# A change to a kernel

A Trainium2 kernel in raw Bass. Each change is traced through the code before it is run; then its result is given, and at the end why.

## The inputs

From the reference program:

~~~python
kernel_name = 'mk_cond_resid_d2_seqx_r2_f672d7'
_drawn_inputs = setup_inputs
def setup_inputs(seed: int=0):
    np.random.seed(seed)
    _w = jnp.asarray
    def _rec_inputs():
        import jax
        import jax.numpy as jnp
        _rk = jax.random.key(seed)
        x = -0.000125 + 0.9999 * jax.random.normal(jax.random.fold_in(_rk, 1), (16, 512, 512), jnp.float32)
        _lenS = 512 - jax.random.randint(jax.random.fold_in(_rk, 7), (16,), 0, max(1, 512 // 4) + 1, jnp.int32)
        _lenS2 = 512 - jax.random.randint(jax.random.fold_in(_rk, 8), (16,), 0, max(1, 512 // 4) + 1, jnp.int32)
        cond_1024 = -0.00493535 + 1.00056 * jax.random.normal(jax.random.fold_in(_rk, 11), (16, 512), jnp.float32)
        return (x, cond_1024)
    x, cond_1024 = _rec_inputs()
    def _L0_cond_setup():
        import jax, jax.numpy as jnp
        import numpy as np
        import math
        N, T, D, H = (64, 256, 512, 512)
        key = jax.random.key(seed)
        k1, k2, k3, k4 = jax.random.split(key, 4)
        x = jax.random.normal(k1, (N, T, D), dtype=jnp.float32)
        h0 = jax.random.normal(k2, (N, H), dtype=jnp.float32)
        Wx = jax.random.normal(k3, (D, 4 * H), dtype=jnp.float32) / math.sqrt(D)
        Wh = jax.random.normal(k4, (H, 4 * H), dtype=jnp.float32) / math.sqrt(H)
        b = jnp.zeros((4 * H,), dtype=jnp.float32)
        return {'x': x, 'h0': h0, 'Wx': Wx, 'Wh': Wh, 'b': b}
    _L0_cond_all = _L0_cond_setup()
    _L0_cond_in = {k: v for k, v in _L0_cond_all.items() if k in ('Wx', 'Wh', 'b')}
    del _L0_cond_all
    def _L1_cond_setup():
        import jax, jax.numpy as jnp
        import numpy as np
        N, T, D, H = (128, 256, 512, 512)
        key = jax.random.key(seed)
        k1, k2, k3, k4 = jax.random.split(key, 4)
        x = jax.random.normal(k1, (N, T, D), dtype=jnp.float32)
        h0 = jax.random.normal(k2, (N, H), dtype=jnp.float32)
        Wx = jax.random.normal(k3, (D, H), dtype=jnp.float32) / np.sqrt(D)
        Wh = jax.random.normal(k4, (H, H), dtype=jnp.float32) / np.sqrt(H)
        b = jnp.zeros((H,), dtype=jnp.float32)
        return {'x': x, 'h0': h0, 'Wx': Wx, 'Wh': Wh, 'b': b}
    _L1_cond_all = _L1_cond_setup()
    _L1_cond_in = {k: v for k, v in _L1_cond_all.items() if k in ('Wx', 'Wh', 'b')}
    del _L1_cond_all
    return {'x': x, 'cond_1024': cond_1024, 'L0_cond_Wx': _L0_cond_in['Wx'], 'L0_cond_Wh': _L0_cond_in['Wh'], 'L0_cond_b': _L0_cond_in['b'], 'L1_cond_Wx': _L1_cond_in['Wx'], 'L1_cond_Wh': _L1_cond_in['Wh'], 'L1_cond_b': _L1_cond_in['b']}
def setup_inputs(seed=0):
    import zlib
    import numpy as np
    out = dict(_drawn_inputs(seed))
    spreads = {'L0_cond_b': (0.0, 0.1), 'L1_cond_b': (0.0, 0.1)}
    factors = {}
    for name, (base, spread) in spreads.items():
        noise = np.random.default_rng([zlib.crc32(name.encode()), seed]).standard_normal(out[name].shape)
        drawn = base * np.exp(spread * noise) if base else spread * noise
        out[name] = jnp.asarray(drawn.astype(out[name].dtype))
    for name, factor in factors.items():
        out[name] = (out[name] * factor).astype(out[name].dtype)
    return out
~~~

## The kernel

This version passes the check below.

~~~python
from contextlib import ExitStack
import numpy as np
import concourse.bass as bass
from concourse import mybir
BATCH, STEPS, DIM = 16, 512, 512
P = 128
SUB = DIM // P
QUADS, QUAD = 4, 32
GATES = 4
HALVES = 2
SUBH = SUB // HALVES
BLOCKS = GATES * SUB
BLOCKSH = BLOCKS // HALVES
COLS, COLSH = BLOCKS * QUAD, BLOCKSH * QUAD
COLS1 = SUB * QUAD
CHUNK = 16
CHUNKS = STEPS // CHUNK
GROUP = 8
GROUPS = STEPS // GROUP
PAIR = 2
PAIRS = STEPS // PAIR
SPAN = 2 * PAIR
SPANS, PER_CHUNK = STEPS // SPAN, CHUNK // SPAN
UNITS_OF_PART = (0, 4, 7, 11, 14)
SLOTS = SPAN * SPANS - 5
Y0_PAIRS = 4
LAG = 4
H_SCALE = 2.0 ** 15
CELL = SUB * BATCH
CELLH = CELL // HALVES
fp32, fp16, i32 = mybir.dt.float32, mybir.dt.float16, mybir.dt.int32
ALU = mybir.AluOpType
ACT = mybir.ActivationFunctionType
def residual_lstm_rnn(nc, xT, h0T, wx0, wh0, b0, wx1, wh1, b1, yT):
    with ExitStack() as ctx:
        def sb(name, shape, dt=fp32):
            return ctx.enter_context(nc.sbuf_tensor(name, shape, dt))
        def pb(name):
            return ctx.enter_context(nc.psum_tensor(name, [P, 512], fp32))
        def sem(name):
            return ctx.enter_context(nc.semaphore(name))
        wx0_sb = sb("wx0_sb", [P, SUB, QUADS, COLS])
        wh0_sb = sb("wh0_sb", [P, SUB, QUADS, COLS])
        wx1_sb = sb("wx1_sb", [P, SUB, QUADS, COLS1])
        wh1_sb = sb("wh1_sb", [P, SUB, QUADS, COLS1])
        wh0_part = [sb(f"wh0_part{i}", [P, SUB, QUADS, COLS], fp16) for i in range(2)]
        wh1_parts = sb("wh1_parts", [P, SUB, QUADS, SUB, 2, QUAD], fp16)
        wx0_sums = sb("wx0_sums", [P, 4, SUBH, QUADS, COLSH])
        b0_sb, b1_sb = sb("b0_sb", [P, COLS]), sb("b1_sb", [P, COLS1])
        b0_diff = sb("b0_diff", [P, COLSH])
        zeros = sb("zeros", [P, 512], fp16)
        largest_slice, largest_slice1 = sb("largest_slice", [P, SUB]), sb("largest_slice1", [P, SUB])
        largest = [sb(f"largest{l}", [P, 1]) for l in range(2)]
        largest_all = [sb(f"largest_all{l}", [P, 1]) for l in range(2)]
        power = [sb(f"power{l}", [P, 1]) for l in range(2)]
        w_scale = [sb(f"w_scale{l}", [P, 1]) for l in range(2)]
        unscale = [sb(f"unscale{l}", [P, 1]) for l in range(2)]
        partition = sb("partition", [P, 1], i32)
        odd = sb("odd", [P, 1], i32)
        mask, mask_half = sb("mask", [P, PAIR]), sb("mask_half", [P, PAIR])
        mask_scaled = [sb(f"mask_scaled{l}", [P, PAIR]) for l in range(2)]
        h_first = sb("h_first", [P, SUB, 2 * BATCH])
        h0_parts = sb("h0_parts", [P, SUB, 2 * BATCH], fp16)
        h1_parts = sb("h1_parts", [P, SUB, 2 * BATCH], fp16)
        x_sb = sb("x_sb", [P, 2, SUB, CHUNK, BATCH])
        x_sums = sb("x_sums", [P, 2, 4, SUBH, PER_CHUNK, PAIR * BATCH])
        v_sb = sb("v_sb", [P, COLSH])
        c22_sb = [sb(f"c22_sb{i}", [P, COLSH]) for i in range(2)]
        y0 = sb("y0", [P, Y0_PAIRS, SUB, PAIR, BATCH])
        y1 = sb("y1", [P, 2, SUB, GROUP, BATCH])
        turned0 = sb("turned0", [P, HALVES, BLOCKSH, 2 * BATCH])
        gates_cell = sb("gates_cell", [P, HALVES, GATES + 1, CELLH])
        uv = sb("uv", [P, HALVES, 2, CELLH])
        o_scaled = sb("o_scaled", [P, HALVES, CELLH])
        h0_full = sb("h0_full", [P, CELL])
        pre0_sb, tanh_c_sb = sb("pre0_sb", [P, BLOCKSH * BATCH]), sb("tanh_c_sb", [P, CELLH])
        rec1_low, rec1_sum = sb("rec1_low", [P, SUB, QUAD]), sb("rec1_sum", [P, SUB, QUAD])
        turned1 = sb("turned1", [P, SUB, 2 * BATCH])
        pre1 = sb("pre1", [P, CELL])
        h1_full = sb("h1_full", [P, CELL])
        rec0_first_ps, rec0_second_ps = [pb(f"rec0_first_ps{parity}") for parity in range(2)], pb("rec0_second_ps")
        in0_ps, c1_ps = [pb(f"in0_ps{i}") for i in range(2)], pb("c1_ps")
        rnn_ps, gate_ps = pb("rnn_ps"), pb("gate_ps")
        rec1_ps = rnn_ps[:, 0:2 * COLS1]
        rec1_by_part = rec1_ps.rearrange("p (b w c) -> p b w c", w=2, c=QUAD)
        in1_ps = [rnn_ps[:, (i + 2) * COLS1:(i + 3) * COLS1] for i in range(2)]
        pre0 = [gate_ps[:, 0:BLOCKSH * BATCH], pre0_sb[:, :]]
        z_ps, v_ps = ([in0_ps[i][:, lo:lo + COLSH] for i in range(2)] for lo in (0, COLSH))
        c11_ps, c12_ps = c1_ps[:, 0:COLSH], c1_ps[:, COLSH:COLS]
        tanh_c = [gate_ps[:, BLOCKSH * BATCH:BLOCKSH * BATCH + CELLH], tanh_c_sb[:, :]]
        wx0_in = [sem(f"wx0_in{k}") for k in range(SUB)]
        wh0_in = [sem(f"wh0_in{k}") for k in range(SUB)]
        wh1_in, wx1_in, b0_in, b1_in, h_in = (sem(n) for n in ("wh1_in", "wx1_in", "b0_in", "b1_in", "h_in"))
        x_in = [sem(f"x_in{i}") for i in range(2)]
        y1_out = [sem(f"y1_out{i}") for i in range(2)]
        zeroed, h_zeroed, cell_zeroed, numbered = sem("zeroed"), sem("h_zeroed"), sem("cell_zeroed"), sem("numbered")
        banks_begun, b0_doubled, wh0_doubled, wx0_doubled = (
            sem("banks_begun"), sem("b0_doubled"), sem("wh0_doubled"), sem("wx0_doubled"))
        prep, largest_done, reduced, masked, scaled = (
            sem("prep"), sem("largest_done"), sem("reduced"), sem("masked"), sem("scaled"))
        w_high, w_low = sem("w_high"), sem("w_low")
        def sem_by_half(name):
            return [sem(f"{name}_{half}") for half in range(HALVES)]
        wx0_summed, x_summed, b0_diff_done = sem("wx0_summed"), sem("x_summed"), sem("b0_diff_done")
        first_biased, first_done = sem("first_biased"), sem("first_done")
        slot_done, z_biased, v_biased, c11_begun = sem("slot_done"), sem("z_biased"), sem("v_biased"), sem("c11_begun")
        v_copied, c12_begun, c22_done = sem("v_copied"), sem("c12_begun"), sem("c22_done")
        seed0_done = sem_by_half("seed0_done")
        rec0_done, turned0_done, pre0_done = (sem_by_half(n) for n in ("rec0_done", "turned0_done", "pre0_done"))
        gates_done, uv_done, cell_done = (sem_by_half(n) for n in ("gates_done", "uv_done", "cell_done"))
        o_scaled_done, tanh_c_done = sem_by_half("o_scaled_done"), sem_by_half("tanh_c_done")
        h0_full_done, h0_ready = sem_by_half("h0_full_done"), sem_by_half("h0_ready")
        y0_done = sem("y0_done")
        in1_biased, in1_done, seed1_done = sem("in1_biased"), sem("in1_done"), sem("seed1_done")
        rec1_done, turned1_done, pre1_done = sem("rec1_done"), sem("turned1_done"), sem("pre1_done")
        rec1_copied, rec1_summed = sem("rec1_copied"), sem("rec1_summed")
        h1_full_done, h1_high, h1_ready, y1_done = (
            sem("h1_full_done"), sem("h1_high"), sem("h1_ready"), sem("y1_done"))
        def rec0_ps(t, half):
            return (rec0_second_ps if half else rec0_first_ps[t % 2])[:, 0:COLSH]
        def slots_until(t):
            return min(t, SLOTS - 1) + 2
        def loads(v):
            return 16 * (v // 2 + 1)
        def g_columns(tile):
            return tile.rearrange("p q (h c) -> p (q h) c", h=HALVES)[:, :, COLSH - SUBH * QUAD:COLSH]
        END = STEPS + LAG + 1
        block = ctx.enter_context(nc.Block())
        @block.sync
        def _(sp):
            sp.dma_start(b0_sb[:, :], b0).then_inc(b0_in, 16)
            for k in range(SUB):
                sp.dma_start(wh0_sb[:, k], wh0[:, k]).then_inc(wh0_in[k], 16)
            sp.dma_start(x_sb[:, 0], xT[0]).then_inc(x_in[0], 16)
            sp.dma_start(b1_sb[:, :], b1).then_inc(b1_in, 16)
            sp.wait_ge(h_zeroed, 1)
            sp.dma_start(h_first[:, :, 0:BATCH], h0T).then_inc(h_in, 16)
            for k in range(SUB):
                sp.dma_start(wx0_sb[:, k], wx0[:, k]).then_inc(wx0_in[k], 16)
            sp.dma_start(wh1_sb[:, :], wh1).then_inc(wh1_in, 16)
            sp.dma_start(wx1_sb[:, :], wx1).then_inc(wx1_in, 16)
            sp.dma_start(x_sb[:, 1], xT[1]).then_inc(x_in[1], 16)
            for t in range(LAG + 1, END):
                v = t // CHUNK
                if t % CHUNK == 0 and v + 1 < CHUNKS:
                    sp.wait_ge(y0_done, t)
                    sp.wait_ge(slot_done, slots_until(t - 6))
                    sp.dma_start(x_sb[:, (v + 1) % 2], xT[v + 1]).then_inc(x_in[(v + 1) % 2], 16)
                s = t - LAG - 1
                if s % GROUP == GROUP - 1:
                    slot = s // GROUP % 2
                    sp.wait_ge(y1_done, s + 1)
                    sp.dma_start(yT[s // GROUP], y1[:, slot]).then_inc(y1_out[slot], 16)
            for slot in range(2):
                sp.wait_ge(y1_out[slot], 16 * GROUPS // 2)
        @block.gpsimd
        def _(pool):
            nc.gpsimd.memset(zeros[:, :], 0.0).then_inc(zeroed, 1)
            nc.gpsimd.memset(h_first[:, :, :], 0.0).then_inc(h_zeroed, 1)
            nc.gpsimd.memset(gates_cell[:, :, GATES], 0.0).then_inc(cell_zeroed, 1)
            nc.gpsimd.iota(partition[:, :], [[0, 1]], 0, 1).then_inc(numbered, 1)
            def reduce_largest(l):
                pool.wait_ge(largest_done, l + 1)
                nc.gpsimd.partition_all_reduce(largest_all[l][:, :], largest[l][:, :], P,
                                               bass.bass_isa.ReduceOp.max).then_inc(reduced, 1)
            def sum_x(v, i):
                x = x_sb[:, v % 2].rearrange("p k (g r t) n -> p r k g (t n)", g=PER_CHUNK, r=2)
                a11, a12, a21, a22 = x[:, 0, 0:SUBH], x[:, 0, SUBH:SUB], x[:, 1, 0:SUBH], x[:, 1, SUBH:SUB]
                sums = x_sums[:, v % 2]
                if i == 0:
                    pool.wait_ge(x_in[v % 2], loads(v))
                    if v >= 2:
                        pool.wait_ge(slot_done, slots_until((v - 1) * CHUNK - 6))
                if i in (1, 3):
                    pool.wait_ge(x_summed, 4 * v + i)
                out, one, op, other = ((sums[:, 0], a21, ALU.add, a22), (sums[:, 1], sums[:, 0], ALU.subtract, a11),
                                       (sums[:, 2], a11, ALU.subtract, a21), (sums[:, 3], a12, ALU.subtract, sums[:, 1]))[i]
                nc.gpsimd.tensor_tensor(out, one, other, op).then_inc(x_summed, 1)
            def sum_wx0(i):
                b11, b12 = wx0_sb[:, 0:SUBH, :, 0:COLSH], wx0_sb[:, 0:SUBH, :, COLSH:COLS]
                b21, b22 = wx0_sb[:, SUBH:SUB, :, 0:COLSH], wx0_sb[:, SUBH:SUB, :, COLSH:COLS]
                if i < 2:
                    pool.wait_ge(wx0_doubled, SUBH * (i + 1))
                if i in (1, 3):
                    pool.wait_ge(wx0_summed, i)
                one, other = ((b12, b11), (b22, wx0_sums[:, 0]), (b22, b12), (b21, wx0_sums[:, 1]))[i]
                nc.gpsimd.tensor_tensor(wx0_sums[:, i], one, other, ALU.subtract).then_inc(wx0_summed, 1)
            pool.wait_ge(b0_doubled, 1)
            nc.gpsimd.tensor_tensor(b0_diff[:, :], b0_sb[:, COLSH:COLS], b0_sb[:, 0:COLSH], ALU.subtract).then_inc(b0_diff_done, 1)
            for i in range(4):
                sum_x(0, i)
            reduce_largest(0)
            for i in range(4):
                sum_wx0(i)
            reduce_largest(1)
            for t in range(STEPS):
                v, c = divmod(t, CHUNK)
                if 3 <= c < 7 and v + 1 < CHUNKS:
                    pool.wait_ge(rec0_done[0], t + 1)
                    sum_x(v + 1, c - 3)
        @block.tensor
        def _(pe):
            def tiles(out, states, weights):
                for q in range(QUADS):
                    last = nc.tensor.matmul(out[QUAD * q:QUAD * (q + 1)], states, weights(q), start=False, stop=True,
                                            tile_position=(0, QUAD * q), skip_group_check=True)
                return last
            def begin_banks():
                pe.wait_ge(zeroed, 1)
                for bank in (*in0_ps, c1_ps, rnn_ps, *rec0_first_ps, rec0_second_ps):
                    for q in range(QUADS):
                        last = nc.tensor.matmul(bank[QUAD * q:QUAD * (q + 1), :], zeros[:, 0:2 * BATCH], zeros[:, :],
                                                start=True, stop=True, tile_position=(0, QUAD * q))
                last.then_inc(banks_begun, 1)
            def x_pair(g, second, k):
                v, c = divmod(SPAN * g, CHUNK)
                c += PAIR if second else 0
                return x_sb[:, v % 2, k, c:c + PAIR].rearrange("p t n -> p (t n)")
            def x_sum(g, i, k):
                return x_sums[:, g // PER_CHUNK % 2, i, k, g % PER_CHUNK]
            def wx0_block(k_half, half):
                return lambda k, q: wx0_sb[:, k_half * SUBH + k, q, half * COLSH:(half + 1) * COLSH]
            def wx0_sum(i):
                return lambda k, q: wx0_sums[:, i, k, q]
            def sums_ready(g, i):
                pe.wait_ge(x_summed, 4 * (g // PER_CHUNK) + i + 1)
                if g == 1:
                    pe.wait_ge(wx0_summed, i + 1)
            def first_span():
                pe.wait_ge(x_in[0], 16)
                pe.wait_ge(first_biased, 1)
                for k_half in range(HALVES):
                    for n, (out, second, half) in enumerate(((c11_ps, 0, 0), (c12_ps, 0, 1), (z_ps[0], 1, 0), (v_ps[0], 1, 1))):
                        for k in range(SUBH):
                            if n == 0:
                                pe.wait_ge(wx0_doubled, k_half * SUBH + k + 1)
                            last = tiles(out, x_pair(0, second, k_half * SUBH + k),
                                         lambda q: wx0_block(k_half, half)(k, q))
                last.then_inc(first_done, 1)
            def units(g, first, end):
                z = z_ps[g % 2]
                products = (
                    (z, lambda k: x_pair(g, 0, k), wx0_block(0, 0)),
                    (v_ps[g % 2], lambda k: x_sum(g, 0, k), wx0_sum(0)),
                    (z, lambda k: x_sum(g, 1, k), wx0_sum(1)),
                    (c11_ps, lambda k: x_pair(g, 0, SUBH + k), wx0_block(1, 0)),
                    (z, lambda k: x_sum(g, 2, k), wx0_sum(2)),
                    (c12_ps, lambda k: x_sum(g, 3, k), wx0_block(1, 1)),
                    (z, lambda k: x_pair(g, 1, SUBH + k), wx0_sum(3)),
                )
                sum_of = {1: 0, 2: 1, 4: 2, 5: 3}
                for u in range(first, end):
                    j, k = divmod(u, 2)
                    if k == 0:
                        if j == 0 and g % PER_CHUNK == 0:
                            pe.wait_ge(x_in[g // PER_CHUNK % 2], loads(g // PER_CHUNK))
                        if j in sum_of:
                            sums_ready(g, sum_of[j])
                    out, states, weights = products[j]
                    last = tiles(out, states(k), lambda q: weights(k, q))
                last.then_inc(slot_done, 1)
            def first_recurrent0():
                for half in range(HALVES):
                    pe.wait_ge(seed0_done[half], 1)
                    for k in range(SUB):
                        last = tiles(rec0_ps(0, half), h_first[:, k],
                                     lambda q: wh0_sb[:, k, q, half * COLSH:(half + 1) * COLSH])
                    last.then_inc(rec0_done[half], 1)
            def recurrent0(t):
                def group(half, k, part):
                    cols = slice(half * COLSH, (half + 1) * COLSH)
                    return tiles(rec0_ps(t, half), h0_parts[:, k], lambda q: wh0_part[part][:, k, q, cols])
                pe.wait_ge(seed0_done[0], t + 1)
                pe.wait_ge(h0_ready[0], t)
                for k in range(SUBH):
                    for part in range(2):
                        group(0, k, part)
                pe.wait_ge(seed0_done[1], t + 1)
                group(1, 0, 0)
                pe.wait_ge(h0_ready[1], t)
                for k in range(SUBH, SUB):
                    for part in range(2):
                        last = group(0, k, part)
                last.then_inc(rec0_done[0], 1)
                for k in range(SUB):
                    for part in range(0 if k else 1, 2):
                        last = group(1, k, part)
                last.then_inc(rec0_done[1], 1)
            def input1(r, half):
                pe.wait_ge(in1_biased, r + 1)
                pe.wait_ge(y0_done, PAIR * (r + 1))
                for k in (range(SUB - 1, SUB) if half else range(SUB - 1)):
                    last = tiles(in1_ps[r % 2], y0[:, r % Y0_PAIRS, k].rearrange("p t n -> p (t n)"), lambda q: wx1_sb[:, k, q])
                if half == HALVES - 1:
                    last.then_inc(in1_done, 1)
            def recurrent1(s):
                if s:
                    pe.wait_ge(h1_ready, s)
                for k in range(SUB):
                    if s:
                        last = tiles(rec1_ps, h1_parts[:, k], lambda q: wh1_parts[:, k, q].rearrange("p b w c -> p (b w c)"))
                    else:
                        last = tiles(rec1_by_part[:, :, 0], h_first[:, k], lambda q: wh1_sb[:, k, q])
                last.then_inc(rec1_done, 1)
            begin_banks()
            first_span()
            units(1, 0, 2)
            for t in range(STEPS + LAG):
                if t == 0:
                    pe.wait_ge(h_in, 16)
                    pe.wait_ge(wh0_doubled, SUB)
                    first_recurrent0()
                    pe.wait_ge(seed0_done[0], 2)
                    pe.wait_ge(c11_begun, 1)
                    units(1, 2, UNITS_OF_PART[2])
                elif t < STEPS:
                    if t == 1:
                        pe.wait_ge(w_low, 1)
                    recurrent0(t)
                    if t < SLOTS:
                        g, part = divmod(t + 5, SPAN)
                        pe.wait_ge(seed0_done[0], t + 2)
                        if part == 0:
                            pe.wait_ge(z_biased, g - 1)
                        elif part == 1:
                            pe.wait_ge(c11_begun, g)
                        elif part == 2:
                            pe.wait_ge(c12_begun, g)
                        else:
                            pe.wait_ge(c22_done, g)
                            if g + 1 < SPANS:
                                pe.wait_ge(v_biased, g)
                        units(g, UNITS_OF_PART[part], UNITS_OF_PART[part + 1])
                s = t - LAG
                if s >= 0:
                    pe.wait_ge(seed1_done, s + 1)
                    if s % 2 and s // 2 + 2 < PAIRS:
                        pe.wait_ge(in1_biased, s // 2 + 3)
                if 2 <= t < STEPS:
                    if t == 2:
                        pe.wait_ge(wx1_in, 16)
                    r, half = divmod(t - 2, PAIR)
                    input1(r, half)
                elif t == STEPS:
                    for half in range(HALVES):
                        input1(PAIRS - 1, half)
                if s == 0:
                    pe.wait_ge(wh1_in, 16)
                    recurrent1(0)
                elif s > 0:
                    if s == 1:
                        pe.wait_ge(w_low, 2)
                    recurrent1(s)
        @block.vector
        def _(dve):
            def abs_max(out, in_):
                return nc.vector.tensor_reduce(out, in_, mybir.AxisListType.X, ALU.max, apply_absolute_value=True)
            def flat(tile):
                return tile.rearrange("p q c -> p (q c)")
            for k in range(SUB):
                dve.wait_ge(wh0_doubled, k + 1)
                last = abs_max(largest_slice[:, k:k + 1], flat(wh0_sb[:, k]))
            last.then_inc(prep, 1)
            dve.wait_ge(prep, 1)
            abs_max(largest[0][:, :], largest_slice[:, :]).then_inc(largest_done, 1)
            dve.wait_ge(numbered, 1)
            nc.vector.tensor_scalar(odd[:, :], partition[:, :], 4, 1, ALU.logical_shift_right,
                                    ALU.bitwise_and).then_inc(prep, 1)
            dve.wait_ge(prep, 2)
            nc.vector.tensor_copy(mask[:, 1:2], odd[:, :]).then_inc(prep, 1)
            dve.wait_ge(prep, 3)
            nc.vector.tensor_scalar(mask[:, 0:1], mask[:, 1:2], -1.0, 1.0, ALU.mult, ALU.add).then_inc(masked, 1)
            def find_scale(l, done):
                dve.wait_ge(reduced, l + 1)
                nc.vector.tensor_scalar(largest_all[l][:, :], largest_all[l][:, :], 2.0 ** -90, None,
                                        ALU.max).then_inc(prep, 1)
                dve.wait_ge(prep, done + 1)
                nc.vector.tensor_scalar(power[l][:, :].bitcast(i32), largest_all[l][:, :].bitcast(i32), 0x7F800000, None,
                                        ALU.bitwise_and).then_inc(prep, 1)
                dve.wait_ge(prep, done + 2)
                nc.vector.tensor_scalar(w_scale[l][:, :].bitcast(i32), power[l][:, :].bitcast(i32), -1.0,
                                        float((2 * 127 + 14) << 23), ALU.mult, ALU.add).then_inc(prep, 1)
                dve.wait_ge(prep, done + 3)
                dve.wait_ge(masked, 1)
                nc.vector.tensor_scalar(mask_scaled[l][:, :], mask[:, :], w_scale[l][:, :], H_SCALE / (l + 1), ALU.mult, ALU.mult)
                if l == 1:
                    nc.vector.tensor_scalar(mask_half[:, :], mask[:, :], 0.5, None, ALU.mult)
                nc.vector.tensor_scalar(unscale[l][:, :], power[l][:, :], (0.5 if l == 0 else 1.0) * 2.0 ** -14 / H_SCALE, None,
                                        ALU.mult).then_inc(scaled, 1)
                dve.wait_ge(scaled, l + 1)
                return done + 3
            def low_part(w32, l, high, low, high_done):
                dve.wait_ge(w_high, high_done)
                return nc.vector.scalar_tensor_tensor(low, w32, w_scale[l][:, :], high, ALU.mult, ALU.subtract)
            done = find_scale(0, 3)
            for k in range(SUB):
                for q in range(QUADS):
                    last = low_part(wh0_sb[:, k, q], 0, wh0_part[0][:, k, q], wh0_part[1][:, k, q], k * QUADS + q + 1)
            last.then_inc(w_low, 1)
            def rnn_largest():
                dve.wait_ge(wh1_in, 16)
                for k in range(SUB):
                    last = abs_max(largest_slice1[:, k:k + 1], flat(wh1_sb[:, k]))
                last.then_inc(prep, 1)
                dve.wait_ge(prep, done + 1)
                abs_max(largest[1][:, :], largest_slice1[:, :]).then_inc(largest_done, 1)
            def rnn_low_parts():
                for k in range(SUB):
                    w32 = wh1_sb[:, k].rearrange("p q (b c) -> p (q b) c", c=QUAD)
                    high, low = (wh1_parts[:, k, :, :, w].rearrange("p q b c -> p (q b) c") for w in range(2))
                    last = low_part(w32, 1, high, low, SUB * QUADS + k + 1)
                last.then_inc(w_low, 1)
            def slices(ap):
                return ap.rearrange("p (s n) -> p s n", n=BATCH)
            def turn0(half, t):
                dve.wait_ge(rec0_done[half], t + 1)
                nc.vector.transpose(turned0[:, half].rearrange("p b n -> p (b n)"),
                                    rec0_ps(t, half)).then_inc(turned0_done[half], 1)
            def add0(half, n):
                dve.wait_ge(turned0_done[half], n)
                nc.vector.tensor_tensor(slices(pre0[half]), turned0[:, half, :, 0:BATCH], turned0[:, half, :, BATCH:],
                                        ALU.add).then_inc(pre0_done[half], 1)
            def begin_c12(g, t):
                dve.wait_ge(slot_done, slots_until(t - 1))
                dve.wait_ge(v_copied, g)
                dve.wait_ge(seed0_done[1], t + 1)
                nc.vector.tensor_tensor(c12_ps, z_ps[g % 2], v_sb[:, :], ALU.add).then_inc(c12_begun, 1)
            def finish_c22(g, t):
                dve.wait_ge(slot_done, slots_until(t - 1))
                if g >= 2:
                    dve.wait_ge(seed0_done[1], SPAN * (g - 1))
                nc.vector.tensor_tensor(c22_sb[g % 2][:, :], z_ps[g % 2], v_sb[:, :], ALU.add).then_inc(c22_done, 1)
            def gate_products(half, n):
                dve.wait_ge(gates_done[half], n)
                nc.vector.scalar_tensor_tensor(uv[:, half], gates_cell[:, half, 0:2], 1.0, gates_cell[:, half, 3:5],
                                               ALU.add, ALU.mult).then_inc(uv_done[half], 1)
            def cell(half, n):
                dve.wait_ge(uv_done[half], n)
                nc.vector.scalar_tensor_tensor(gates_cell[:, half, GATES], uv[:, half, 1], 0.5, uv[:, half, 0],
                                               ALU.mult, ALU.add).then_inc(cell_done[half], 1)
            def state_cols(half):
                return slice(half * CELLH, (half + 1) * CELLH), slice(half * SUBH, (half + 1) * SUBH)
            def state_high(half, n):
                cols, subs = state_cols(half)
                dve.wait_ge(tanh_c_done[half], n)
                nc.vector.tensor_tensor(h0_parts[:, subs, 0:BATCH], slices(o_scaled[:, half]), slices(tanh_c[half]), ALU.mult)
            def state_full(half, n):
                cols, subs = state_cols(half)
                nc.vector.tensor_tensor(h0_full[:, cols], o_scaled[:, half], tanh_c[half],
                                        ALU.mult).then_inc(h0_full_done[half], 1)
            def state_low(half, n):
                cols, subs = state_cols(half)
                dve.wait_ge(h0_full_done[half], n)
                nc.vector.tensor_tensor(h0_parts[:, subs, BATCH:], slices(h0_full[:, cols]), h0_parts[:, subs, 0:BATCH],
                                        ALU.subtract).then_inc(h0_ready[half], 1)
            def add_y0(t):
                v = t // CHUNK
                if t % CHUNK == 0:
                    dve.wait_ge(x_in[v % 2], loads(v))
                nc.vector.scalar_tensor_tensor(y0[:, t // PAIR % Y0_PAIRS, :, t % PAIR], slices(h0_full[:, :]), 1.0 / H_SCALE,
                                               x_sb[:, v % 2, :, t % CHUNK], ALU.mult, ALU.add).then_inc(y0_done, 1)
            def sum1(s):
                dve.wait_ge(rec1_copied, s + 1)
                nc.vector.tensor_tensor(rec1_sum[:, :, :], rec1_by_part[:, :, 0], rec1_low[:, :, :],
                                        ALU.add).then_inc(rec1_summed, 1)
            def turn1(s):
                dve.wait_ge(rec1_summed, s + 1)
                nc.vector.transpose(turned1[:, :].rearrange("p b n -> p (b n)"),
                                    rec1_sum[:, :].rearrange("p b c -> p (b c)")).then_inc(turned1_done, 1)
            def add1(s):
                dve.wait_ge(turned1_done, s + 1)
                nc.vector.tensor_tensor(slices(pre1[:, :]), turned1[:, :, 0:BATCH], turned1[:, :, BATCH:],
                                        ALU.add).then_inc(pre1_done, 1)
            def state1_high(s):
                dve.wait_ge(h1_full_done, s + 1)
                nc.vector.tensor_scalar(h1_parts[:, :, 0:BATCH], slices(h1_full[:, :]), H_SCALE, None,
                                        ALU.mult).then_inc(h1_high, 1)
            def state1_low(s):
                dve.wait_ge(h1_high, s + 1)
                nc.vector.scalar_tensor_tensor(h1_parts[:, :, BATCH:], slices(h1_full[:, :]), H_SCALE, h1_parts[:, :, 0:BATCH],
                                               ALU.mult, ALU.subtract).then_inc(h1_ready, 1)
            def add_y1(s):
                slot = s // GROUP % 2
                if s % GROUP == 0 and s >= 2 * GROUP:
                    dve.wait_ge(y1_out[slot], 16 * (s // GROUP // 2))
                nc.vector.tensor_tensor(y1[:, slot, :, s % GROUP], y0[:, s // PAIR % Y0_PAIRS, :, s % PAIR],
                                        slices(h1_full[:, :]), ALU.add).then_inc(y1_done, 1)
            for t in range(END):
                n, s = t + 1, t - LAG - 1
                lstm, rnn = t < STEPS, s >= 0
                g, part = divmod(t + 5, SPAN)
                if t == 0:
                    rnn_largest()
                    dve.wait_ge(cell_zeroed, 1)
                if rnn:
                    sum1(s)
                    turn1(s)
                if lstm:
                    if t < SLOTS and part == 2:
                        begin_c12(g, t)
                    elif t < SLOTS and part == 3:
                        finish_c22(g, t)
                    turn0(0, t)
                if rnn:
                    add1(s)
                if lstm:
                    add0(0, n)
                    turn0(1, t)
                    add0(1, n)
                    gate_products(0, n)
                    cell(0, n)
                if rnn:
                    state1_high(s)
                    state1_low(s)
                if lstm:
                    gate_products(1, n)
                    state_high(0, n)
                    cell(1, n)
                    state_full(0, n)
                    state_low(0, n)
                    state_high(1, n)
                    state_full(1, n)
                    state_low(1, n)
                if rnn:
                    add_y1(s)
                if lstm:
                    add_y0(t)
                if t == 2:
                    find_scale(1, done + 1)
                elif t == 3:
                    rnn_low_parts()
        @block.scalar
        def _(act):
            def double(tile):
                return nc.scalar.activation(tile, tile, ACT.Copy, scale=2.0)
            def bias_z(g):
                return nc.scalar.activation(z_ps[g % 2], b0_sb[:, 0:COLSH], ACT.Copy)
            def bias_v(g):
                return nc.scalar.activation(v_ps[g % 2], b0_diff[:, :], ACT.Copy)
            def copy_v(g):
                if g >= 2:
                    act.wait_ge(c22_done, g - 1)
                nc.scalar.activation(v_sb[:, :], v_ps[g % 2], ACT.Copy).then_inc(v_copied, 1)
            def begin_c11(g):
                return nc.scalar.activation(c11_ps, z_ps[g % 2], ACT.Copy)
            def bias1(r):
                nc.scalar.activation(in1_ps[r % 2], b1_sb[:, :], ACT.Copy).then_inc(in1_biased, 1)
            def flat(tile):
                return tile.rearrange("p q c -> p (q c)")
            def high_part(w32, l, high):
                nc.scalar.activation(high, w32, ACT.Copy, scale=w_scale[l][:, :]).then_inc(w_high, 1)
            def seed0(half, t):
                g, part = divmod(t, SPAN)
                source = ((c11_ps, c12_ps) if part < PAIR else (z_ps[g % 2], c22_sb[g % 2][:, :]))[half]
                if half == 0 and t >= 2:
                    act.wait_ge(turned0_done[0], t - 1)
                if half == 1 and t >= 1:
                    act.wait_ge(turned0_done[1], t)
                own = (mask_scaled[0] if t else mask)[:, t % PAIR:t % PAIR + 1]
                return nc.scalar.activation(rec0_ps(t, half), source, ACT.Copy, scale=own).then_inc(seed0_done[half], 1)
            def in1_by_part(i):
                return in1_ps[i].rearrange("p (b w c) -> p b w c", w=1, c=QUAD).broadcast_to([P, SUB, 2, QUAD])
            def seed1(s):
                act.wait_ge(in1_done, s // PAIR + 1)
                if s:
                    act.wait_ge(rec1_summed, s)
                own = (mask_scaled[1] if s else mask_half)[:, s % PAIR:s % PAIR + 1]
                nc.scalar.activation(rec1_by_part, in1_by_part(s // PAIR % 2), ACT.Copy, scale=own).then_inc(seed1_done, 1)
            def copy_low1(s):
                act.wait_ge(rec1_done, s + 1)
                nc.scalar.activation(rec1_low[:, :, :], rec1_by_part[:, :, 1], ACT.Copy).then_inc(rec1_copied, 1)
            def tanh1(s):
                act.wait_ge(pre1_done, s + 1)
                nc.scalar.activation(h1_full[:, :], pre1[:, :], ACT.Tanh,
                                     scale=unscale[1][:, :] if s else 1.0).then_inc(h1_full_done, 1)
            def gates(half, t):
                act.wait_ge(pre0_done[half], t + 1)
                nc.scalar.activation(gates_cell[:, half, 0:GATES].rearrange("p g n -> p (g n)"), pre0[half],
                                     ACT.Tanh, scale=unscale[0][:, :] if t else 0.5).then_inc(gates_done[half], 1)
            def o_half(half, t):
                act.wait_ge(gates_done[half], t + 1)
                nc.scalar.activation(o_scaled[:, half], gates_cell[:, half, 2], ACT.Copy, bias=H_SCALE / 2,
                                     scale=H_SCALE / 2).then_inc(o_scaled_done[half], 1)
            def tanh_cell(half, t):
                act.wait_ge(cell_done[half], t + 1)
                nc.scalar.activation(tanh_c[half], gates_cell[:, half, GATES], ACT.Tanh,
                                     scale=0.5).then_inc(tanh_c_done[half], 1)
            act.wait_ge(b0_in, 16)
            double(g_columns(b0_sb[:, :].rearrange("p (q c) -> p q c", q=1))).then_inc(b0_doubled, 1)
            for k in range(SUB):
                act.wait_ge(wh0_in[k], 16)
                double(g_columns(wh0_sb[:, k])).then_inc(wh0_doubled, 1)
            act.wait_ge(banks_begun, 1)
            act.wait_ge(b0_doubled, 1)
            for out, cols in ((c11_ps, 0), (c12_ps, COLSH), (z_ps[0], 0)):
                nc.scalar.activation(out, b0_sb[:, cols:cols + COLSH], ACT.Copy)
            nc.scalar.activation(v_ps[0], b0_sb[:, COLSH:COLS], ACT.Copy)
            bias_z(1)
            act.wait_ge(b0_diff_done, 1)
            bias_v(1).then_inc(first_biased, 1)
            act.wait_ge(b1_in, 16)
            for r in range(2):
                bias1(r)
            high_parts = [(k, q) for k in range(SUB) for q in range(QUADS)]
            for k in range(SUB):
                act.wait_ge(wx0_in[k], 16)
                double(g_columns(wx0_sb[:, k])).then_inc(wx0_doubled, 1)
                act.wait_ge(scaled, 1)
                for j, q in high_parts[2 * k:2 * k + 2]:
                    high_part(wh0_sb[:, j, q], 0, wh0_part[0][:, j, q])
            for j, q in high_parts[2 * SUB:2 * SUB + 3]:
                high_part(wh0_sb[:, j, q], 0, wh0_part[0][:, j, q])
            act.wait_ge(masked, 1)
            act.wait_ge(first_done, 1)
            seed0(0, 0)
            seed0(1, 0)
            nc.scalar.activation(c22_sb[0][:, :], v_ps[0], ACT.Copy)
            for j, q in high_parts[2 * SUB + 3:]:
                high_part(wh0_sb[:, j, q], 0, wh0_part[0][:, j, q])
            for t in range(END):
                s = t - LAG
                g, part = divmod(t + 5, SPAN)
                ahead = t < SLOTS
                if t < STEPS:
                    act.wait_ge(slot_done, slots_until(t - 1))
                    if t:
                        seed0(1, t)
                if s >= 1:
                    copy_low1(s - 1)
                if t < STEPS:
                    if ahead and part == 2:
                        copy_v(g)
                    if t + 1 < STEPS:
                        seed0(0, t + 1)
                    if part == 0 and g < SPANS:
                        act.wait_ge(seed0_done[0], t + 2)
                        bias_z(g).then_inc(z_biased, 1)
                    elif part == 1 and ahead:
                        act.wait_ge(seed0_done[0], t + 2)
                        begin_c11(g).then_inc(c11_begun, 1)
                    elif part == 3 and g + 1 < SPANS:
                        bias_v(g + 1).then_inc(v_biased, 1)
                if t == 3:
                    act.wait_ge(scaled, 2)
                    for k in range(SUB):
                        high_part(wh1_sb[:, k].rearrange("p q (b c) -> p (q b) c", c=QUAD), 1,
                                  wh1_parts[:, k, :, :, 0].rearrange("p q b c -> p (q b) c"))
                if 0 <= s < STEPS:
                    seed1(s)
                if t < STEPS:
                    gates(0, t)
                if s >= 1:
                    tanh1(s - 1)
                if t < STEPS:
                    o_half(0, t)
                    gates(1, t)
                    tanh_cell(0, t)
                if s >= 0 and s % 2 and s // 2 + 2 < PAIRS:
                    act.wait_ge(seed1_done, s + 1)
                    bias1(s // 2 + 2)
                if t < STEPS:
                    o_half(1, t)
                    tanh_cell(1, t)
def kernel(x, cond_1024, L0_cond_Wx, L0_cond_Wh, L0_cond_b, L1_cond_Wx, L1_cond_Wh, L1_cond_b):
    import concourse.bacc as bacc
    from concourse.bass_utils import run_bass_kernel_spmd
    def laid(a, shape, order):
        return np.ascontiguousarray(np.asarray(a).reshape(shape).transpose(order))
    def gates(a):
        a = np.asarray(a)
        return a.reshape(*a.shape[:-1], GATES, HALVES, SUBH * P).swapaxes(-3, -2).reshape(a.shape)
    def in_tiles(w, blocks):
        return laid(w, (SUB, P, blocks, QUADS, QUAD), (1, 0, 3, 2, 4)).reshape(P, SUB, QUADS, blocks * QUAD)
    def on_rows(b, blocks):
        return np.repeat(laid(b, (blocks, QUADS, QUAD), (1, 0, 2)).reshape(QUADS, blocks * QUAD), QUAD, axis=0)
    arrays = {
        "xT": laid(x, (BATCH, CHUNKS, CHUNK, SUB, P), (1, 4, 3, 2, 0)),
        "h0T": laid(cond_1024, (BATCH, SUB, P), (2, 1, 0)),
        "wx0": in_tiles(gates(L0_cond_Wx), BLOCKS),
        "wh0": in_tiles(gates(L0_cond_Wh), BLOCKS),
        "b0": on_rows(gates(L0_cond_b), BLOCKS),
        "wx1": in_tiles(L1_cond_Wx, SUB),
        "wh1": in_tiles(L1_cond_Wh, SUB),
        "b1": on_rows(L1_cond_b, SUB),
    }
    nc = bacc.Bacc("TRN2", target_bir_lowering=False, num_devices=1)
    args = [nc.dram_tensor(n, a.shape, mybir.dt.from_np(a.dtype), kind="ExternalInput").ap() for n, a in arrays.items()]
    out = nc.dram_tensor("yT", (GROUPS, P, SUB, GROUP, BATCH), fp32, kind="ExternalOutput").ap()
    residual_lstm_rnn(nc, *args, out)
    r = run_bass_kernel_spmd(nc, [arrays], core_ids=[0])
    y = np.asarray(r.results[0]["yT"])
    return np.ascontiguousarray(y.transpose(4, 0, 3, 2, 1)).reshape(BATCH, STEPS, DIM)
~~~

## The check

Each version is built for the chip and then run in the instruction-level simulator with its race detector on. The run must end, and the outputs must be finite and agree with the reference within bounds. A version can fail by a data race, a semaphore race, a deadlock, NaN or inf, wrong values, a read of memory that it has not written, or a refusal by the build. The simulator fills memory that was never written with NaN and refuses most reads of bytes that still belong to an earlier tile.

## Change 1, to the kernel above

~~~diff
--- before.py
+++ after.py
@@ -494,12 +494,14 @@
                     dve.wait_ge(cell_zeroed, 1)
                 if rnn:
                     sum1(s)
+                if lstm and t < SLOTS:
+                    if part == 2:
+                        begin_c12(g, t)
+                    elif part == 3:
+                        finish_c22(g, t)
+                if rnn:
                     turn1(s)
                 if lstm:
-                    if t < SLOTS and part == 2:
-                        begin_c12(g, t)
-                    elif t < SLOTS and part == 3:
-                        finish_c22(g, t)
                     turn0(0, t)
                 if rnn:
                     add1(s)
@@ -508,9 +510,11 @@
                     turn0(1, t)
                     add0(1, n)
                     gate_products(0, n)
+                if rnn:
+                    state1_high(s)
+                if lstm:
                     cell(0, n)
                 if rnn:
-                    state1_high(s)
                     state1_low(s)
                 if lstm:
                     gate_products(1, n)
@@ -520,10 +524,10 @@
                     state_low(0, n)
                     state_high(1, n)
                     state_full(1, n)
-                    state_low(1, n)
                 if rnn:
                     add_y1(s)
                 if lstm:
+                    state_low(1, n)
                     add_y0(t)
                 if t == 2:
                     find_scale(1, done + 1)
@@ -628,8 +632,6 @@
                 if s >= 1:
                     copy_low1(s - 1)
                 if t < STEPS:
-                    if ahead and part == 2:
-                        copy_v(g)
                     if t + 1 < STEPS:
                         seed0(0, t + 1)
                     if part == 0 and g < SPANS:
@@ -638,6 +640,7 @@
                     elif part == 1 and ahead:
                         act.wait_ge(seed0_done[0], t + 2)
                         begin_c11(g).then_inc(c11_begun, 1)
+                        copy_v(g)
                     elif part == 3 and g + 1 < SPANS:
                         bias_v(g + 1).then_inc(v_biased, 1)
                 if t == 3:
~~~

### Trace

1. The diff, hunk by hunk.
 - DVE loop: `begin_c12`/`finish_c22` move ahead of `turn1(s)`. They touch `z_ps`, `v_sb`, `c12_ps`, `c22_sb`, `slot_done`, `v_copied`, `seed0_done[1]`, `c12_begun` and `c22_done`.
 - DVE loop: `state1_high(s)` moves ahead of `cell(0, n)`. It touches `h1_full`, `h1_parts`, `h1_full_done` and `h1_high`.
 - DVE loop: `add_y1(s)` moves ahead of `state_low(1, n)`. The two calls touch `y1`, `y0`, `h1_full`, `y1_out`, `y1_done`, `h0_full`, `h0_full_done[1]`, `h0_parts` and `h0_ready[1]`.
 - ACT loop: `copy_v(g)` leaves part 2, where it ran before `seed0(0, t + 1)`.
 - ACT loop: `copy_v(g)` enters part 1, after `begin_c11(g)`. It reads `v_ps[g % 2]` in bank `in0_ps[g % 2]`, writes `v_sb`, waits on `c22_done` and increments `v_copied`.

2. `begin_c12` before `turn1`. Can its wait stall `sum1`/`turn1` in a cycle? It needs `slot_done >= slots_until(t - 1)` = t+1, the units PE issued at t-1. `sum1(s)` has already passed `rec1_copied`, fed by the `recurrent1` that PE issues after those units in the same iteration. For t < 5 there is no rnn step, and the old order stands. It also needs `v_copied >= g`, now given at t-1, and `seed0_done[1] >= t+1`, which ACT gives early in iteration t before any wait on DVE's iteration t. `finish_c22` has the same slot wait. No cycle.

3. `state1_high(s)` before `cell(0, n)`. It waits for `h1_full_done >= s+1`, from `tanh1`. ACT issues that after `gates(0, t)` and before `tanh_cell(0, t)`, and it needs only `pre1_done`, incremented by `add1(s)` earlier on DVE. ACT does not need `cell_done` to reach it. `state1_low` still waits on `h1_high >= s+1`. Closed.

4. `add_y1(s)` before `state_low(1, n)`. At s=16 it waits `y1_out[0] >= 16`, a DMA sent once `y1_done` reached 8, long before. At s=504, slot 1: `16 * (63 // 2)` = 496, that is 31 earlier stores. None needs the delayed `h0_ready[1]`. `state_low` keeps its `h0_full_done` wait, and `add_y0` still follows it. Closed.

5. `copy_v(g)` in part 1, semaphore counts. For g=2, t=4, it waits `c22_done >= 1`, given by `finish_c22(1)` at t=2. For general g, `finish_c22(g-1)` runs at t-2, so v_sb's last reader is done before it is overwritten. The `c12_begun` reader of v_sb precedes that on DVE. The count is safe and no deadlock arises.

6. Is `v_ps` finished in part 1? For the middle trip g=2, t=4, ACT has waited `slot_done >= slots_until(3)` = 5. The increments are 1 from `units(1, 0, 2)` and then t+2 at each t, so 5 is t=3, part 0, `units(2, 0, 4)`. Units 2 and 3 are j=1, the v product. The value is complete there.
 For the first trip t=0, `divmod(5, 4)` gives g=1, part=1. ACT waits only `slots_until(-1)` = 1, which is `units(1, 0, 2)`: z alone. The v product is in PE's `units(1, 2, UNITS_OF_PART[2])`, issued at t=0 after `pe.wait_ge(c11_begun, 1)`. So `copy_v(1)` follows `begin_c11(1)` on ACT while units 2 and 3 write the very columns it reads. At g=1 it has no `c22_done` wait. `c11_begun` fires at the end of `begin_c11`, before `copy_v` is done, and PE's wait for `seed0_done[0] >= 2` is met earlier still. Nothing orders the read with the write.

7. What did the old place give? At t=1, part 2, ACT had waited `slots_until(0)` = 2, so the t=0 units were complete, and PE's next writes to that bank waited on `c12_begun`, itself behind `v_copied`. Both sides were ordered. The new place has neither.

8. Later trips, t=4: PE's part 1 does `units(2, 4, 7)`, whose units 4 and 5 write `z_ps[0]`. That is the same bank as `v_ps[0]`, all quadrants. PE waits `c11_begun >= 2`, again before `copy_v(2)`. The Trainium skill's PSUM page says a TensorE write and a ScalarE read of one bank and quadrant collide even at disjoint columns. This recurs for every g up to the last, g=127 at t=504. Could `h0_ready` order them? It concerns step t-1 and is met without `copy_v` of step t. The suspicion stands.

9. Consequence for values: at t=0 the copy can hold `b0_diff` without the product, or part of it, so `c12_ps` and `c22_sb[1]` would come out wrong too. Yet that is downstream of the unordered access.

10. Weighing: the DVE moves are sound. The moved `copy_v` meets an unordered same-column PSUM read and write at t=0, on every schedule, then a same-bank conflict each span. Wrong values would only follow. The forecast is a data race reported at the first `copy_v`.

Verdict before the run: it fails with a data race (chance of passing: 3 in 100).

### Result

The version failed with a data race.

~~~text
PsumBankConflict: PSUM bank conflict (core 0): PE WRITE(in0_ps1) and the earlier Activation READ(in0_ps1) both use PSUM bank 4, partitions 0-31, and nothing orders them: the earlier instruction is Activation instruction #39 and engine PE is only synchronized with Activation instructions through #38.
Prior Instruction I-79547 : ACT Activation out=[dt.float32@v_sb_set:[[256, 128], [1, 256]]] in=[dt.float32@in0_ps1_set+256:[[512, 128], [1, 256]], 0, 1, 0] func=ActivationFunctionType.Copy  update:S[v_copied]++1
Current Instruction I-835 :  PE Matmult wait:S[wx0_summed]>=1 out=[dt.float32@in0_ps1_set+256:[[512, 32], [1, 256]]] in=[dt.float32@wx0_sums_set:[[8192, 128], [1, 256]], dt.float32@x_sums_set+32:[[2048, 128], [1, 32]]] start_tensor_calc=False stop_tensor_calc=True tile_size=(128, 32) tile_position=(0, 0) 
~~~

## Trying a fix

Step 6 already found this: ACT instruction #39 (I-79547) is `copy_v(1)` reading `in0_ps1` at +256, and PE's I-835, waiting `wx0_summed` >= 1, is unit 2 of `units(1, 2, UNITS_OF_PART[2])`. PE is synchronized only through #38, consistent with `begin_c11(1)`. The copy must follow that product, so it needs part 2.

~~~diff
--- before.py
+++ after.py
@@ -641,4 +641,5 @@
                         act.wait_ge(seed0_done[0], t + 2)
                         begin_c11(g).then_inc(c11_begun, 1)
+                    elif part == 2 and ahead:
                         copy_v(g)
                     elif part == 3 and g + 1 < SPANS:
~~~

In part 2, `slots_until(t - 1)` covers the v product, and PE's next writes to that bank wait for `c12_begun`, which follows `v_copied`. The copy stays behind `seed0(0, t + 1)`, whose wait on `turned0_done[0]` asks only for DVE's previous step, so no cycle arises. `v_copied` keeps one increment per span, up to t=505. The remaining risk is a fault in the retained DVE moves that the first race hid; their waits trace clean. Chance of passing: 93 in 100.

The patched version passed the check.

The run confirms that the copy is ordered in part 2 and that the DVE moves pass with it; the patched version was not run on a chip. It cures the fault and gives up the part 1 place, but keeps the copy behind `seed0(0, t + 1)`. "One increment per span" skips span 0: the increments are g=1 to 127. "Needs part 2" holds for g=1 only as long as no wait is added: in part 1 at t=0 a wait for `slot_done >= 2` before the copy would order it after the product too. For g >= 2 a copy in part 1 ahead of `begin_c11` would also be ordered.

## Why change 1 failed

Two engines that use one PSUM bank and quadrant must be ordered, even at disjoint columns. The Trainium skill's PSUM page states this and reports a collision error and wrong reads on the chip; besides, the copy may take an unfinished v. Before the change, the wait on `slot_done` ordered the product before the copy, and `v_copied` followed by `c12_begun` ordered the copy before PE's next writes. A chip run of the failing version: not run.

The trace in hindsight. Step 6 decided it, and step 7 correctly names both old protections. Recounted: `slots_until(-1)` = 1, `slots_until(3)` = 5, g=127 part 1 at t=504, `16 * (63 // 2)` = 496.

The same-bank conflict of step 8 for g >= 2 is not shown by the message, which stops at g=1; the code supports it. The patched version lacks it because PE's part 2 units wait for `c12_begun`, and its part 1 units come before the copy, covered by `slots_until(t - 1)`. Step 9's wrong values were not run. The DVE moves of steps 2 to 4 stay in the patched version, whose pass settles them together for the simulator, not each alone.

To carry over. When a PSUM read is moved, find what orders it after another engine's earlier writes to that bank and quadrant, and before that engine's next ones; an increment that comes before the read cannot order those next writes after it. Check the first trip separately, where the prologue may leave the producing matmuls to a later slot.
